# A change to a kernel

A Trainium2 kernel in Tile for eight cores. Each change is traced through the code before it is run; then its result is given, and at the end why.

## The inputs

From the reference program:

~~~python
kernel_name = 'mk_xattn_ffn_d1_seqx_r8_ecbbb5'
~~~

The reference program's inputs, by name, type and shape, before any split over the cores:

~~~text
x: bfloat16 [64, 128, 128]
ctx_768: bfloat16 [64, 77, 96]
L0_xattn_Wq: bfloat16 [128, 1024]
L0_xattn_Wk: bfloat16 [96, 1024]
L0_xattn_Wv: bfloat16 [96, 1024]
L0_xattn_Wo: bfloat16 [1024, 128]
L0_xattn_bo: bfloat16 [128]
L0_ffn_w_gate: bfloat16 [512, 128]
L0_ffn_w_up: bfloat16 [512, 128]
L0_ffn_w_down: bfloat16 [128, 512]
~~~

## The kernel

This version passes the check below.

~~~python
import concourse.bass as bass
import concourse.replica_groups as rg
from concourse import mybir
from concourse.masks import make_identity
BF = mybir.dt.bfloat16
F16 = mybir.dt.float16
F32 = mybir.dt.float32
I32 = mybir.dt.int32
ALU = mybir.AluOpType
ACTF = mybir.ActivationFunctionType
AX = mybir.AxisListType
ET = mybir.EngineType
ALL = ("core_a", "core_b", "hbm")
G = 4
NK = 77
LIMIT = 1e25
RND = 1536.0
def input_shard_spec():
    return {"x": (ALL, None, None), "ctx_768": (ALL, None, None)}
def peer(arm, logical):
    node = arm.node_id_4
    dst = rg.logical_to_physical_core_id(logical % 128, node)
    a = rg.CoreAddress.from_physical(dst)
    return a.pnc, a.rid, rg.get_dma_mask_from_physical(arm.pa.phys, dst)
def arrivals(arm):
    base, node = arm.logical - arm.logical % 8, arm.node_id_4
    me = rg.logical_to_physical_core_id(base % 128, node)
    return sum(
        rg.get_dma_mask_from_physical(rg.logical_to_physical_core_id((base + r) % 128, node), me).bit_count()
        for r in range(1, 8)
    )
def kernel(tc, ins, outs):
    nc = tc.nc
    out = outs[0]
    V, A, P, T, S = nc.vector, nc.scalar, nc.gpsimd, nc.tensor, nc.sync
    from contextlib import ExitStack
    with ExitStack() as es:
        cst = es.enter_context(tc.sbuf_pool(name="cst", bufs=1))
        wk = es.enter_context(tc.sbuf_pool(name="wk", bufs=3))
        ps = es.enter_context(tc.psum_pool(name="ps", bufs=2))
        recv = [cst.tile([128, 7, 256], BF, name=f"recv{g}") for g in range(G)]
        x_sb = cst.tile([128, G, 2, 128], BF, name="x_sb")
        ctx_sb = cst.tile([128, 5, 96], BF, name="ctx_sb")
        wq_sb = cst.tile([128, 1024], BF, name="wq_sb")
        wk_sb = cst.tile([128, 1024], BF, name="wk_sb")
        wv_sb = cst.tile([128, 1024], BF, name="wv_sb")
        wo_sb = cst.tile([128, 8, 128], BF, name="wo_sb")
        bo_sb = cst.tile([128, 128], BF, name="bo_sb")
        wf_sb = cst.tile([128, 3, 512], BF, name="wf_sb")
        x_v = ins["x"].rearrange("(g b) t d -> g (b t) d", g=G).rearrange("g (p j) d -> p g j d", j=2)
        c_v = ins["ctx_768"].rearrange("b k c -> (b k) c")
        S.dma_start(out=x_sb[:, 0:1], in_=x_v[:, 0:1])
        A.dma_start(out=ctx_sb[:, 0:4], in_=c_v[0:512].rearrange("(c p) d -> p c d", p=128))
        A.dma_start(out=ctx_sb[0:104, 4], in_=c_v[512:616])
        S.dma_start(out=wk_sb[0:96], in_=ins["L0_xattn_Wk"][:, :])
        S.dma_start(out=x_sb[:, 1:G], in_=x_v[:, 1:G])
        S.dma_start(out=wq_sb[:], in_=ins["L0_xattn_Wq"][:, :])
        A.dma_start(out=wv_sb[0:96], in_=ins["L0_xattn_Wv"][:, :])
        S.dma_start(out=wo_sb[:], in_=ins["L0_xattn_Wo"].rearrange("(c p) o -> p c o", p=128))
        P.memset(bo_sb[:], 0.0)
        S.dma_start(out=bo_sb[0:1, :], in_=ins["L0_xattn_bo"].rearrange("(o d) -> o d", o=1))
        S.dma_start(out=wf_sb[:, 0], in_=ins["L0_ffn_w_gate"].rearrange("(p c) d -> p (c d)", c=4))
        S.dma_start(out=wf_sb[:, 1], in_=ins["L0_ffn_w_up"].rearrange("(p c) d -> p (c d)", c=4))
        S.dma_start(out=wf_sb[:, 2], in_=ins["L0_ffn_w_down"][:, :])
        idb = cst.tile([128, 128], BF, name="idb")
        make_identity(nc, idb[:])
        idh = cst.tile([128, 128], F16, name="idh")
        one0 = cst.tile([128, 128], BF, name="one0")
        V.memset(one0[:], 1.0)
        onef = cst.tile([128, 128], F32, name="onef")
        P.memset(onef[:], 1.0)
        mhalf = cst.tile([128, G, 2], F32, name="mhalf")
        V.memset(mhalf[:], -0.5)
        wake = cst.tile([128, 1], F32, name="wake")
        A.activation(wake[:], one0[:, 0:1], ACTF.Exp)
        xnT = cst.tile([128, G, 256], BF, name="xnT")
        ctxT = cst.tile([128, 616], BF, name="ctxT")
        V.memset(wk_sb[96:128], 0.0)
        V.memset(wv_sb[96:128], 0.0)
        V.memset(ctxT[96:128], 0.0)
        QT = cst.tile([128, G, 8, 256], BF, name="QT")
        KT = cst.tile([128, G, 8, 154], BF, name="KT")
        VV = cst.tile([128, 8, 16, 66], BF, name="VV")
        V.memset(VV[64:128, 0:2], 0.0)
        ptb = [cst.tile([128, 2, 4, 128], BF, name=f"ptb{i}") for i in range(3)]
        V.memset(ptb[0][64:128], 0.0)
        P.memset(ptb[1][64:128], 0.0)
        P.memset(VV[0:NK, 0:2, :, 64:65], 1.0)
        P.tensor_copy(idh[:], idb[:])
        den = cst.tile([128, 8, 2, 2, 4], F32, name="den")
        x1 = cst.tile([128, G, 2, 128], F32, name="x1")
        wgu = cst.tile([128, 2, 512], BF, name="wgu")
        wd = cst.tile([128, 4, 128], BF, name="wd")
        xo = cst.tile([128, G, 256], BF, name="xo")
        ot = cst.tile([128, G, 8, 2, 2, 64], BF, name="ot")
        mv1 = cst.tile([128, G, 2, 2], F32, name="mv1")
        rs1 = cst.tile([128, G, 2], F32, name="rs1")
        nb1 = cst.tile([128, G, 2], F32, name="nb1")
        def evac(eng, dst, src):
            if eng is A:
                A.copy(dst, src)
            else:
                V.tensor_copy(dst, src)
        def stats(dst, src, nm):
            st = wk.tile([128, 2, 6], F32, name=f"st_{nm}", tag="st")
            for j in range(2):
                V.bn_stats(st[:, j], src[:, j])
            for j in range(2):
                V.bn_aggr(dst[:, j], st[:, j])
        st1 = cst.tile([128, G, 2, 6], F32, name="st1")
        def ln1_stats(g):
            for j in range(2):
                V.bn_stats(st1[:, g, j], x_sb[:, g, j])
            for j in range(2):
                V.bn_aggr(mv1[:, g, j], st1[:, g, j])
        def ln1_rstd(gs):
            V.tensor_scalar(rs1[:, gs], mv1[:, gs, :, 1], 1e-5, None, ALU.add)
            P.tensor_tensor(rs1[:, gs], rs1[:, gs], mhalf[:, gs], ALU.pow)
        def ln1_shift(gs):
            V.scalar_tensor_tensor(nb1[:, gs], mv1[:, gs, :, 0], -1.0, rs1[:, gs], ALU.mult, ALU.mult)
        xns = {}
        def ln1_apply(g, eng):
            xn = wk.tile([128, 2, 128], BF, name=f"xn{g}", tag="xn")
            for j in range(2):
                eng.tensor_scalar(xn[:, j], x_sb[:, g, j], rs1[:, g, j:j + 1], nb1[:, g, j:j + 1], ALU.mult, ALU.add)
            xns[g] = xn
        def ln1_t(g):
            xn = xns.pop(g)
            pt = ps.tile([128, 2, 128], BF, name=f"xt{g}", tag="sm", bufs=3)
            for j in range(2):
                T.transpose(pt[:, j], xn[:, j], idb[:])
            V.tensor_copy(xnT[:, g], pt[:].rearrange("p j t -> p (j t)"))
        def ctx_t():
            pt = ps.tile([96, 616], BF, name="ctxT_ps", tag="sm", bufs=3)
            for c in range(5):
                n = 128 if c < 4 else 104
                T.transpose(pt[:, c * 128:c * 128 + n], ctx_sb[0:n, c], idb[0:n, 0:n])
            A.copy(ctxT[0:96], pt[:])
        def qt(g, c, eng):
            pq = ps.tile([128, 2, 256], F32, name=f"q{g}{c}", tag="sm", bufs=3)
            for i in range(2):
                T.matmul(pq[:, i], wq_sb[:, bass.ts(2 * c + i, 128)], xnT[:, g], start=True, stop=True)
            evac(eng, QT[:, g, 2 * c:2 * c + 2], pq[:])
        def kt(g, c, eng):
            n = 3 if c < 2 else 2
            pk = ps.tile([128, 3, 154], F32, name=f"k{g}{c}", tag="sm", bufs=3)
            for i in range(n):
                T.matmul(pk[:, i], wk_sb[:, bass.ts(3 * c + i, 128)], ctxT[:, g * 154:(g + 1) * 154], start=True, stop=True)
            evac(eng, KT[:, g, 3 * c:3 * c + n], pk[:, 0:n])
        def vv(b, i, eng):
            pv = ps.tile([NK, 512], F32, name=f"v{b}{i}", tag="sm", bufs=3)
            T.matmul(pv[:], ctxT[:, b * NK:(b + 1) * NK], wv_sb[:, bass.ts(i, 512)], start=True, stop=True)
            evac(eng, VV[0:NK, b, 8 * i:8 * i + 8, 0:64], pv[:].rearrange("k (h d) -> k h d", d=64))
        pts, ons, pTs = {}, {}, {}
        sps, oks = {}, {}
        def scores(n):
            b, c = divmod(n, 2)
            g, hb = divmod(b, 2)
            sp = [ps.tile([NK, 4, 128], F32, name=f"s{n}{s}", tag="s", bufs=3) for s in range(2)]
            for i in range(4):
                for s in range(2):
                    pr = 4 * c + i
                    rows = slice(64 * s, 64 * s + 64)
                    T.matmul(
                        sp[s][:, i].rearrange("k (j p) -> k j p", j=2),
                        KT[rows, g, pr, hb * NK:(hb + 1) * NK],
                        QT[rows, g, pr].rearrange("d (j h p) -> d j h p", j=2, h=2)[:, :, hb],
                        start=True, stop=True,
                    )
            sps[n] = sp
        def expo(n, s):
            A.activation(ptb[n % 3][0:NK, s], sps[n][s][:], ACTF.Exp, scale=0.125)
        def heads_mm(n, s):
            b, c = divmod(n, 2)
            pt = ptb[n % 3]
            o = ps.tile([128, 4, 65], F32, name=f"o{n}{s}", tag="o", bufs=2)
            for i in range(4):
                T.matmul(o[:, i], pt[:, s, i], VV[:, b, 2 * (4 * c + i) + s, 0:65], start=True, stop=True)
            V.reciprocal(den[:, b, c, s], o[:, :, 64])
            oks[n, s] = o
        def heads_norm(n, s):
            b, c = divmod(n, 2)
            o = oks.pop((n, s))
            if c == 0 and s == 0:
                ons[b] = wk.tile([128, 2, 4, 2, 64], BF, name=f"on{b}", tag="on")
            V.tensor_tensor(
                ons[b][:, c, :, s], o[:, :, 0:64],
                den[:, b, c, s].unsqueeze(2).to_broadcast([128, 4, 64]), ALU.mult,
            )
            if c == 1 and s == 1:
                g, hb = divmod(b, 2)
                ob = ons.pop(b)
                for j in range(2):
                    S.dma_start_transpose(
                        out=ot[:, g, :, j, hb],
                        in_=ob[64 * j:64 * j + 64].rearrange("p c i s d -> p (c i s d)"),
                    )
        def wo(g):
            y = ps.tile([128, 2, 128], F32, name=f"y{g}", tag="sm", bufs=3)
            for j in range(2):
                for pr in range(8):
                    T.matmul(y[:, j], ot[:, g, pr, j].rearrange("p h t -> p (h t)"), wo_sb[:, pr], start=pr == 0, stop=False)
                T.matmul(y[:, j], one0[:], bo_sb[:], start=False, stop=True)
            V.tensor_tensor(x1[:, g], y[:], x_sb[:, g], ALU.add)
        asum = cst.tile([128, 3], F32, name="asum")
        wm = cst.tile([128, 3], F32, name="wm")
        wr = cst.tile([128, 3], F32, name="wr")
        t1s = []
        def ternary_sum(w):
            V.tensor_reduce(asum[:, w:w + 1], wf_sb[:, w], AX.X, ALU.add, apply_absolute_value=True)
        def ternary_mean():
            msum = ps.tile([128, 3], F32, name="msum", tag="sm", bufs=3)
            T.matmul(msum[:], onef[:], asum[:], start=True, stop=True)
            V.tensor_scalar(wm[:], msum[:], 1.0 / 65536, 1e-5, ALU.mult, ALU.max)
            V.reciprocal(wr[:], wm[:])
            for w in range(3):
                t1 = wk.tile([128, 512], F16, name=f"t1{w}", tag="t1")
                P.tensor_scalar(t1[:], wf_sb[:, w], wr[:, w:w + 1], RND, ALU.mult, ALU.add)
                t1s.append(t1)
        def ternary_clip(w):
            V.tensor_scalar(t1s[w][:], t1s[w][:], RND + 1.0, RND - 1.0, ALU.min, ALU.max)
        def ternary_b(w):
            t1 = t1s[w]
            pw = ps.tile([128, 4, 128], F16, name=f"pw{w}", tag="sm", bufs=3)
            for c in range(4):
                src = t1[:, bass.ts(c, 128)] if w < 2 else t1[:].rearrange("o (p c) -> o c p", c=4)[:, c]
                T.transpose(pw[:, c], src, idh[:])
            dst = wgu[:, w] if w < 2 else wd[:].rearrange("p c o -> p (c o)")
            V.tensor_scalar(dst, pw[:].rearrange("p c o -> p (c o)"), -RND, None, ALU.add)
        hqs, dhs = {}, {}
        mv2 = cst.tile([128, G, 2, 2], F32, name="mv2")
        st2 = cst.tile([128, G, 2, 6], F32, name="st2")
        rs2 = cst.tile([128, G, 2], F32, name="rs2")
        c2 = cst.tile([128, G, 2, 128], F32, name="c2")
        am2 = cst.tile([128, G, 2], F32, name="am2")
        ri2 = cst.tile([128, G, 2], F32, name="ri2")
        f2 = cst.tile([128, G, 2], F32, name="f2")
        dq2 = cst.tile([128, G, 3, 2], F32, name="dq2")
        q2 = cst.tile([128, 8, 128], F16, name="q2")
        def ffn_a(g):
            for j in range(2):
                V.bn_stats(st2[:, g, j], x1[:, g, j])
            for j in range(2):
                V.bn_aggr(mv2[:, g, j], st2[:, g, j])
            V.tensor_scalar(rs2[:, g], mv2[:, g, :, 1], 1e-5, None, ALU.add)
            for j in range(2):
                P.tensor_scalar(c2[:, g, j], x1[:, g, j], -1.0, mv2[:, g, j, 0:1], ALU.mult, ALU.add)
            P.tensor_tensor(rs2[:, g], rs2[:, g], mhalf[:, g], ALU.pow)
        def ffn_b(g):
            V.tensor_reduce(am2[:, g], c2[:, g], AX.X, ALU.max, apply_absolute_value=True)
            V.tensor_tensor(am2[:, g], am2[:, g], rs2[:, g], ALU.mult)
            V.tensor_scalar(am2[:, g], am2[:, g], 1e-5, None, ALU.max)
            V.reciprocal(ri2[:, g], am2[:, g])
            V.scalar_tensor_tensor(f2[:, g], ri2[:, g], -127.0, rs2[:, g], ALU.mult, ALU.mult)
            for w in range(2):
                P.tensor_scalar(dq2[:, g, w], am2[:, g], wm[:, w:w + 1], 1.0 / 127, ALU.mult, ALU.mult)
            P.tensor_scalar(dq2[:, g, 2], ri2[:, g], wr[:, 1:2], 1e-5, ALU.mult, ALU.mult)
        qTs, pus, sgs, hTs = {}, {}, {}, {}
        def quant_x(t):
            g, j = divmod(t, 2)
            P.tensor_scalar(q2[:, t], c2[:, g, j], f2[:, g, j:j + 1], RND, ALU.mult, ALU.add)
        def codes_t(t):
            pq = ps.tile([128, 128], F16, name=f"pq{t}", tag="sm", bufs=3)
            T.transpose(pq[:], q2[:, t], idh[:])
            qT = wk.tile([128, 128], BF, name=f"qT{t}", tag="qT")
            A.activation(qT[:], pq[:], ACTF.Copy, bias=-RND)
            qTs[t] = qT
        def gate_up(t):
            g, j = divmod(t, 2)
            qT = qTs.pop(t)
            pg = ps.tile([128, 512], F32, name=f"pg{t}", tag="s", bufs=3)
            T.matmul(pg[:], qT[:], wgu[:, 0], start=True, stop=True)
            pu = ps.tile([128, 512], F32, name=f"pu{t}", tag="s", bufs=3)
            T.matmul(pu[:], qT[:], wgu[:, 1], start=True, stop=True)
            sg = wk.tile([128, 512], F32, name=f"sg{t}", tag="sg")
            A.activation(sg[:], pg[:], ACTF.Silu, scale=dq2[:, g, 0, j:j + 1])
            pus[t], sgs[t] = pu, sg
        hs, ahs, ths = {}, {}, {}
        def hid_mul(t):
            h = wk.tile([128, 512], F32, name=f"h{t}", tag="h")
            V.tensor_tensor(h[:], sgs.pop(t)[:], pus.pop(t)[:], ALU.mult)
            hs[t] = h
        def hid_max(t):
            ah = wk.tile([128, 1], F32, name=f"ah{t}", tag="ah")
            V.tensor_reduce(ah[:], hs[t][:], AX.X, ALU.max, apply_absolute_value=True)
            ahs[t] = ah
        def hid_floor(t):
            g, j = divmod(t, 2)
            th = wk.tile([128, 1], F32, name=f"th{t}", tag="th")
            V.tensor_scalar(th[:], ahs.pop(t)[:], 1.0 / 127, dq2[:, g, 2, j:j + 1], ALU.mult, ALU.max)
            ths[t] = th
        def hid_q(t):
            g, j = divmod(t, 2)
            th = ths.pop(t)
            fh = wk.tile([128, 1], F32, name=f"fh{t}", tag="fh")
            V.reciprocal(fh[:], th[:])
            hq = wk.tile([128, 512], F16, name=f"hq{t}", tag="hq")
            P.tensor_scalar(hq[:], hs.pop(t)[:], fh[:], RND, ALU.mult, ALU.add)
            dh = wk.tile([128, 1], F32, name=f"dh{t}", tag="dh", bufs=4)
            P.tensor_scalar(dh[:], th[:], dq2[:, g, 1, j:j + 1], wm[:, 2:3], ALU.mult, ALU.mult)
            hqs[t], dhs[t] = hq, dh
        def hidden_t(t):
            hq = hqs.pop(t)
            ph = ps.tile([128, 4, 128], F16, name=f"ph{t}", tag="sm", bufs=3)
            for k in range(4):
                T.transpose(ph[:, k], hq[:, bass.ts(k, 128)], idh[:])
            hT = wk.tile([128, 4, 128], BF, name=f"hT{t}", tag="hTs")
            A.activation(hT[:], ph[:], ACTF.Copy, bias=-RND)
            hTs[t] = hT
        pys = {}
        def down(t):
            hT = hTs.pop(t)
            py = ps.tile([128, 128], F32, name=f"py{t}", tag="o", bufs=2)
            for k in range(4):
                T.matmul(py[:], hT[:, k], wd[:, k], start=k == 0, stop=k == 3)
            pys[t] = py
        def result(t):
            g, j = divmod(t, 2)
            V.scalar_tensor_tensor(xo[:, g, bass.ts(j, 128)], pys.pop(t)[:], dhs.pop(t)[:], x1[:, g, j], ALU.mult, ALU.add)
        gd = cst.tile([128, 2], F32, name="gd")
        gf = cst.tile([1, 2], F32, name="gf")
        gi = cst.tile([1, 1], I32, name="gi")
        def guard():
            V.tensor_reduce(gd[:, 0:1], den[:], AX.XYZW, ALU.max)
            V.tensor_reduce(gd[:, 1:2], den[:], AX.XYZW, ALU.min)
            V.reciprocal(gd[:, 1:2], gd[:, 1:2])
            V.tensor_scalar(gd[:], gd[:], LIMIT, None, ALU.is_le)
            pg = ps.tile([1, 2], F32, name="guard", tag="sm", bufs=3)
            T.matmul(pg[:], onef[:, 0:1], gd[:], start=True, stop=True)
            V.tensor_copy(gf[:], pg[:])
            V.tensor_tensor(gi[:], gf[:, 0:1], gf[:, 1:2], ALU.add)
            return nc.values_load(gi[:], engines=[ET.PE, ET.Activation, ET.DVE, ET.Pool, ET.SP], min_val=0, max_val=256)
        def safe_heads():
            with tc.For_i(0, G) as g:
                with tc.For_i(0, 8) as pr:
                    qz = wk.tile([128, 256], BF, name="qz", tag="qz")
                    V.tensor_copy(qz[:], QT[:, bass.ds(g, 1), bass.ds(pr, 1)].rearrange("d a b t -> d (a b t)"))
                    kz = wk.tile([128, 2, 154], BF, name="kz", tag="kz")
                    V.memset(kz[:], 0.0)
                    for s in range(2):
                        rows = slice(64 * s, 64 * s + 64)
                        V.tensor_copy(kz[rows, s], KT[rows, bass.ds(g, 1), bass.ds(pr, 1)].rearrange("d a b k -> d (a b k)"))
                    for j in range(2):
                        for hb in range(2):
                            nm = f"{j}{hb}"
                            pe = wk.tile([64, 2, NK], BF, name=f"gp{nm}", tag="gp")
                            mx = wk.tile([64, 3, 2], F32, name=f"gm{nm}", tag="gm")
                            for s in range(2):
                                sp = ps.tile([64, NK], F32, name=f"gs{nm}{s}", tag="s", bufs=3)
                                T.matmul(sp[:], qz[:, 128 * j + 64 * hb:128 * j + 64 * hb + 64], kz[:, s, hb * NK:(hb + 1) * NK], start=True, stop=True)
                                V.tensor_reduce(mx[:, 0, s:s + 1], sp[:], AX.X, ALU.max)
                                V.tensor_scalar(mx[:, 0, s:s + 1], mx[:, 0, s:s + 1], -0.125, None, ALU.mult)
                                A.activation(pe[:, s], sp[:], ACTF.Exp, scale=0.125, bias=mx[:, 0, s:s + 1])
                            V.tensor_reduce(mx[:, 1], pe[:], AX.X, ALU.add)
                            V.reciprocal(mx[:, 2], mx[:, 1])
                            pq = ps.tile([NK, 2, 64], BF, name=f"gt{nm}", tag="sm", bufs=3)
                            for s in range(2):
                                T.transpose(pq[:, s], pe[:, s], idb[0:64, 0:64])
                            pt = wk.tile([NK, 2, 64], BF, name=f"gq{nm}", tag="gq")
                            V.tensor_copy(pt[:], pq[:])
                            o = ps.tile([64, 2, 64], F32, name=f"go{nm}", tag="o", bufs=2)
                            for s in range(2):
                                vh = VV[0:NK, bass.ds(2 * g + hb, 1), bass.ds(2 * pr + s, 1), 0:64].rearrange("k a b e -> k (a b e)")
                                T.matmul(o[:, s], pt[:, s], vh, start=True, stop=True)
                            on = wk.tile([64, 2, 64], BF, name=f"gn{nm}", tag="gn")
                            for s in range(2):
                                V.tensor_scalar(on[:, s], o[:, s], mx[:, 2, s:s + 1], None, ALU.mult)
                            po = ps.tile([128, 64], BF, name=f"gr{nm}", tag="sm", bufs=3)
                            T.transpose(po[:], on[:].rearrange("t s e -> t (s e)"), idb[0:64, 0:64])
                            V.tensor_copy(ot[:, bass.ds(g, 1), bass.ds(pr, 1), j, hb].rearrange("d a b t -> d (a b t)"), po[:])
        warm = ps.tile([128, 8, 128], BF, name="warm", tag="sm", bufs=3)
        for i in range(24):
            T.transpose(warm[:, i % 8], idb[:], idb[:])
        es.enter_context(tc.manual_schedule(engines={ET.PE, ET.Activation, ET.DVE, ET.Pool}))
        nop = lambda: None
        ln1_stats(0)
        ln1_rstd(slice(0, 1))
        ln1_stats(1)
        ctx_t()
        kt(0, 0, A)
        kt(0, 1, A)
        kt(0, 2, A)
        ln1_shift(slice(0, 1))
        ln1_apply(0, V)
        ln1_t(0)
        vv(0, 0, A)
        ln1_stats(2)
        qt(0, 0, V)
        qt(0, 1, A)
        scores(0)
        expo(0, 0)
        expo(0, 1)
        ln1_stats(3)
        ln1_rstd(slice(1, G))
        qt(0, 2, V)
        vv(0, 1, A)
        qt(0, 3, V)
        ln1_shift(slice(1, G))
        ln1_apply(1, P)
        P.memset(ptb[2][64:128], 0.0)
        ln1_apply(2, P)
        ln1_apply(3, P)
        for b in range(2, 8):
            P.memset(VV[64:128, b], 0.0)
            P.memset(VV[0:NK, b, :, 64:65], 1.0)
        units = [[] for n in range(16)]
        units[0] = [lambda: vv(1, 0, A), lambda: vv(1, 1, V)]
        for g in range(1, G):
            units[4 * g - 4] += [lambda g=g: (ln1_t(g), kt(g, 0, A))][:1]
            units[4 * g - 3] += [lambda g=g: kt(g, 1, A), lambda g=g: qt(g, 0, V), lambda g=g: qt(g, 1, A)]
            units[4 * g - 2] += [lambda g=g: kt(g, 2, A), lambda g=g: qt(g, 2, V), lambda g=g: qt(g, 3, A)]
            units[4 * g - 1] += [lambda g=g: vv(2 * g, 0, A), lambda g=g: vv(2 * g, 1, V)]
            units[4 * g] += [lambda g=g: vv(2 * g + 1, 0, A), lambda g=g: vv(2 * g + 1, 1, V)]
        fill = [[] for n in range(16)]
        for w in range(3):
            fill[2 + w].append(lambda w=w: ternary_sum(w))
            fill[6 + w].append(lambda w=w: ternary_clip(w))
        units[12] += [lambda: ternary_b(0)]
        units[13] += [nop, lambda: ternary_b(1), nop]
        fill[13] += [lambda: wo(2)]
        units[14] += [lambda: ternary_b(2), nop, nop]
        units[15] += [nop, nop, nop]
        fill[5].append(ternary_mean)
        fill[5].append(lambda: wo(0))
        fill[9].append(lambda: wo(1))
        for g in range(G - 1):
            fill[4 * g + 6].append(lambda g=g: ffn_a(g))
            fill[4 * g + 7].append(lambda g=g: ffn_b(g))
        fill[13] += [lambda: quant_x(0), lambda: quant_x(1)]
        for n in range(16):
            u = units[n] + [nop] * 3
            if n < 15:
                scores(n + 1)
                expo(n + 1, 0)
            u[0]()
            heads_mm(n, 0)
            if n < 15:
                expo(n + 1, 1)
            u[1]()
            heads_norm(n, 0)
            heads_mm(n, 1)
            u[2]()
            for f in u[3:] + fill[n]:
                f()
            heads_norm(n, 1)
        A.activation(wake[:], wake[:], ACTF.Silu)
        quant_x(2)
        quant_x(3)
        ok = guard()
        with tc.If(ok < 256, preferred_fallthrough_block=False):
            safe_heads()
            for g in range(G - 1):
                wo(g)
                ffn_a(g)
                ffn_b(g)
            for t in range(4):
                quant_x(t)
        codes_t(0)
        codes_t(1)
        gate_up(0)
        codes_t(2)
        gate_up(1)
        hid_mul(0)
        o_v = out.rearrange("(r g b) t d -> g r (b t) d", r=8, g=G).rearrange("g r (p j) d -> g p r (j d)", j=2)
        with tc.collective(replica_groups=[list(range(8))], shared_outs=[r[:] for r in recv], sems=G) as cc:
            def send(g):
                for arm in tc.SwitchCoreId([ET.Pool, ET.SP]):
                    rank = arm.logical % 8
                    if rank == 0:
                        S.dma_start(out=o_v[g, :, 0], in_=xo[:, g])
                        cc.wait_entry_barrier(synchronizes=[recv[g][:]])
                        cc.wait_inc(cc.sems[g], arrivals(arm), acquire=[recv[g][:]])
                        S.dma_start(out=o_v[g, :, 1:8], in_=recv[g][:])
                    else:
                        pnc, rid, mask = peer(arm, arm.logical - rank)
                        cc.remote_dma(recv[g][:, rank - 1], xo[:, g], remote_sem=cc.sems[g],
                                      pid=pnc, routing_id=rid, dma_engine_mask=mask)
            for t in range(10):
                if t == 1:
                    wo(3)
                    ffn_a(3)
                if t == 2:
                    ffn_b(3)
                if t < 8:
                    hid_max(t)
                if t + 4 < 8:
                    quant_x(t + 4)
                if t + 3 < 8:
                    codes_t(t + 3)
                if t + 2 < 8:
                    gate_up(t + 2)
                if t >= 2:
                    down(t - 2)
                if t + 1 < 8:
                    hid_mul(t + 1)
                if t < 8:
                    hid_floor(t)
                if t >= 2:
                    result(t - 2)
                if t < 8:
                    hid_q(t)
                if 1 <= t < 9:
                    hidden_t(t - 1)
                if t >= 3 and t % 2:
                    send((t - 3) // 2)
~~~

## The check

Each version is built for the chip and then run in the instruction-level simulator with its race detector on. The run must end, and the outputs must be finite and agree with the reference within bounds. A version can fail by a data race, a semaphore race, a deadlock, NaN or inf, wrong values, a read of memory that it has not written, or a refusal by the build. The simulator fills memory that was never written with NaN and refuses most reads of bytes that still belong to an earlier tile. Tile gives a tile its slot at its first write; tiles of one tag take their slots in the order in which the code first writes them, while other ready work may be reordered; a deadlock over slots is found when the kernel is built.

## Change 1, to the kernel above

~~~diff
--- before.py
+++ after.py
@@ -57,8 +57,7 @@
         S.dma_start(out=wq_sb[:], in_=ins["L0_xattn_Wq"][:, :])
         A.dma_start(out=wv_sb[0:96], in_=ins["L0_xattn_Wv"][:, :])
         S.dma_start(out=wo_sb[:], in_=ins["L0_xattn_Wo"].rearrange("(c p) o -> p c o", p=128))
-        P.memset(bo_sb[:], 0.0)
-        S.dma_start(out=bo_sb[0:1, :], in_=ins["L0_xattn_bo"].rearrange("(o d) -> o d", o=1))
+        S.dma_start(out=bo_sb[:], in_=ins["L0_xattn_bo"].rearrange("(o d) -> o d", o=1).to_broadcast([128, 128]))
         S.dma_start(out=wf_sb[:, 0], in_=ins["L0_ffn_w_gate"].rearrange("(p c) d -> p (c d)", c=4))
         S.dma_start(out=wf_sb[:, 1], in_=ins["L0_ffn_w_up"].rearrange("(p c) d -> p (c d)", c=4))
         S.dma_start(out=wf_sb[:, 2], in_=ins["L0_ffn_w_down"][:, :])
@@ -195,13 +194,18 @@
                         out=ot[:, g, :, j, hb],
                         in_=ob[64 * j:64 * j + 64].rearrange("p c i s d -> p (c i s d)"),
                     )
-        def wo(g):
-            y = ps.tile([128, 2, 128], F32, name=f"y{g}", tag="sm", bufs=3)
-            for j in range(2):
-                for pr in range(8):
-                    T.matmul(y[:, j], ot[:, g, pr, j].rearrange("p h t -> p (h t)"), wo_sb[:, pr], start=pr == 0, stop=False)
-                T.matmul(y[:, j], one0[:], bo_sb[:], start=False, stop=True)
-            V.tensor_tensor(x1[:, g], y[:], x_sb[:, g], ALU.add)
+        xb = cst.tile([128, G, 2, 128], F32, name="xb")
+        def bias(g):
+            for j in range(2):
+                P.tensor_tensor(xb[:, g, j], x_sb[:, g, j], bo_sb[:], ALU.add)
+        ys = {}
+        def wo_mm(g, j):
+            if j == 0:
+                ys[g] = ps.tile([128, 2, 128], F32, name=f"y{g}", tag="sm", bufs=3)
+            for pr in range(8):
+                T.matmul(ys[g][:, j], ot[:, g, pr, j].rearrange("p h t -> p (h t)"), wo_sb[:, pr], start=pr == 0, stop=pr == 7)
+        def wo_add(g):
+            V.tensor_tensor(x1[:, g], ys.pop(g)[:], xb[:, g], ALU.add)
         asum = cst.tile([128, 3], F32, name="asum")
         wm = cst.tile([128, 3], F32, name="wm")
         wr = cst.tile([128, 3], F32, name="wr")
@@ -212,6 +216,7 @@
             msum = ps.tile([128, 3], F32, name="msum", tag="sm", bufs=3)
             T.matmul(msum[:], onef[:], asum[:], start=True, stop=True)
             V.tensor_scalar(wm[:], msum[:], 1.0 / 65536, 1e-5, ALU.mult, ALU.max)
+        def ternary_mean2():
             V.reciprocal(wr[:], wm[:])
             for w in range(3):
                 t1 = wk.tile([128, 512], F16, name=f"t1{w}", tag="t1")
@@ -237,24 +242,33 @@
         f2 = cst.tile([128, G, 2], F32, name="f2")
         dq2 = cst.tile([128, G, 3, 2], F32, name="dq2")
         q2 = cst.tile([128, 8, 128], F16, name="q2")
-        def ffn_a(g):
-            for j in range(2):
-                V.bn_stats(st2[:, g, j], x1[:, g, j])
-            for j in range(2):
-                V.bn_aggr(mv2[:, g, j], st2[:, g, j])
-            V.tensor_scalar(rs2[:, g], mv2[:, g, :, 1], 1e-5, None, ALU.add)
-            for j in range(2):
-                P.tensor_scalar(c2[:, g, j], x1[:, g, j], -1.0, mv2[:, g, j, 0:1], ALU.mult, ALU.add)
-            P.tensor_tensor(rs2[:, g], rs2[:, g], mhalf[:, g], ALU.pow)
-        def ffn_b(g):
-            V.tensor_reduce(am2[:, g], c2[:, g], AX.X, ALU.max, apply_absolute_value=True)
-            V.tensor_tensor(am2[:, g], am2[:, g], rs2[:, g], ALU.mult)
-            V.tensor_scalar(am2[:, g], am2[:, g], 1e-5, None, ALU.max)
-            V.reciprocal(ri2[:, g], am2[:, g])
-            V.scalar_tensor_tensor(f2[:, g], ri2[:, g], -127.0, rs2[:, g], ALU.mult, ALU.mult)
-            for w in range(2):
-                P.tensor_scalar(dq2[:, g, w], am2[:, g], wm[:, w:w + 1], 1.0 / 127, ALU.mult, ALU.mult)
-            P.tensor_scalar(dq2[:, g, 2], ri2[:, g], wr[:, 1:2], 1e-5, ALU.mult, ALU.mult)
+        qT2 = cst.tile([128, 8, 128], BF, name="qT2")
+        def ln2(g):
+            def stat():
+                for j in range(2):
+                    V.bn_stats(st2[:, g, j], x1[:, g, j])
+            def aggr():
+                for j in range(2):
+                    V.bn_aggr(mv2[:, g, j], st2[:, g, j])
+            def eps():
+                V.tensor_scalar(rs2[:, g], mv2[:, g, :, 1], 1e-5, None, ALU.add)
+                for j in range(2):
+                    P.tensor_scalar(c2[:, g, j], x1[:, g, j], -1.0, mv2[:, g, j, 0:1], ALU.mult, ALU.add)
+                P.tensor_tensor(rs2[:, g], rs2[:, g], mhalf[:, g], ALU.pow)
+            def amax():
+                V.tensor_reduce(am2[:, g], c2[:, g], AX.X, ALU.max, apply_absolute_value=True)
+            def scale():
+                V.tensor_tensor(am2[:, g], am2[:, g], rs2[:, g], ALU.mult)
+            def floor():
+                V.tensor_scalar(am2[:, g], am2[:, g], 1e-5, None, ALU.max)
+            def recip():
+                V.reciprocal(ri2[:, g], am2[:, g])
+            def factor():
+                V.scalar_tensor_tensor(f2[:, g], ri2[:, g], -127.0, rs2[:, g], ALU.mult, ALU.mult)
+                for w in range(2):
+                    P.tensor_scalar(dq2[:, g, w], am2[:, g], wm[:, w:w + 1], 1.0 / 127, ALU.mult, ALU.mult)
+                P.tensor_scalar(dq2[:, g, 2], ri2[:, g], wr[:, 1:2], 1e-5, ALU.mult, ALU.mult)
+            return [stat, aggr, eps, amax, scale, floor, recip, factor]
         qTs, pus, sgs, hTs = {}, {}, {}, {}
         def quant_x(t):
             g, j = divmod(t, 2)
@@ -262,16 +276,13 @@
         def codes_t(t):
             pq = ps.tile([128, 128], F16, name=f"pq{t}", tag="sm", bufs=3)
             T.transpose(pq[:], q2[:, t], idh[:])
-            qT = wk.tile([128, 128], BF, name=f"qT{t}", tag="qT")
-            A.activation(qT[:], pq[:], ACTF.Copy, bias=-RND)
-            qTs[t] = qT
+            A.activation(qT2[:, t], pq[:], ACTF.Copy, bias=-RND)
         def gate_up(t):
             g, j = divmod(t, 2)
-            qT = qTs.pop(t)
             pg = ps.tile([128, 512], F32, name=f"pg{t}", tag="s", bufs=3)
-            T.matmul(pg[:], qT[:], wgu[:, 0], start=True, stop=True)
+            T.matmul(pg[:], qT2[:, t], wgu[:, 0], start=True, stop=True)
             pu = ps.tile([128, 512], F32, name=f"pu{t}", tag="s", bufs=3)
-            T.matmul(pu[:], qT[:], wgu[:, 1], start=True, stop=True)
+            T.matmul(pu[:], qT2[:, t], wgu[:, 1], start=True, stop=True)
             sg = wk.tile([128, 512], F32, name=f"sg{t}", tag="sg")
             A.activation(sg[:], pg[:], ACTF.Silu, scale=dq2[:, g, 0, j:j + 1])
             pus[t], sgs[t] = pu, sg
@@ -317,19 +328,22 @@
         def result(t):
             g, j = divmod(t, 2)
             V.scalar_tensor_tensor(xo[:, g, bass.ts(j, 128)], pys.pop(t)[:], dhs.pop(t)[:], x1[:, g, j], ALU.mult, ALU.add)
-        gd = cst.tile([128, 2], F32, name="gd")
-        gf = cst.tile([1, 2], F32, name="gf")
+        gd = cst.tile([128, 4], F32, name="gd")
         gi = cst.tile([1, 1], I32, name="gi")
-        def guard():
-            V.tensor_reduce(gd[:, 0:1], den[:], AX.XYZW, ALU.max)
-            V.tensor_reduce(gd[:, 1:2], den[:], AX.XYZW, ALU.min)
-            V.reciprocal(gd[:, 1:2], gd[:, 1:2])
+        def guard_part(i):
+            part = den[:, 0:7] if i == 0 else den[:, 7:8]
+            V.tensor_reduce(gd[:, i:i + 1], part, AX.XYZW, ALU.max)
+            V.tensor_reduce(gd[:, 2 + i:3 + i], part, AX.XYZW, ALU.min)
+        def guard_flags():
+            V.reciprocal(gd[:, 2:4], gd[:, 2:4])
+        def guard_sum():
             V.tensor_scalar(gd[:], gd[:], LIMIT, None, ALU.is_le)
-            pg = ps.tile([1, 2], F32, name="guard", tag="sm", bufs=3)
-            T.matmul(pg[:], onef[:, 0:1], gd[:], start=True, stop=True)
-            V.tensor_copy(gf[:], pg[:])
-            V.tensor_tensor(gi[:], gf[:, 0:1], gf[:, 1:2], ALU.add)
-            return nc.values_load(gi[:], engines=[ET.PE, ET.Activation, ET.DVE, ET.Pool, ET.SP], min_val=0, max_val=256)
+            pg = ps.tile([1, 1], F32, name="guard", tag="sm", bufs=3)
+            for i in range(4):
+                T.matmul(pg[:], onef[:, 0:1], gd[:, i:i + 1], start=i == 0, stop=i == 3)
+            V.tensor_copy(gi[:], pg[:])
+        def guard_load():
+            return nc.values_load(gi[:], engines=[ET.PE, ET.Activation, ET.DVE, ET.Pool, ET.SP], min_val=0, max_val=512)
         def safe_heads():
             with tc.For_i(0, G) as g:
                 with tc.For_i(0, 8) as pr:
@@ -387,14 +401,14 @@
         ln1_stats(2)
         qt(0, 0, V)
         qt(0, 1, A)
+        qt(0, 2, V)
         scores(0)
         expo(0, 0)
+        qt(0, 3, A)
         expo(0, 1)
         ln1_stats(3)
         ln1_rstd(slice(1, G))
-        qt(0, 2, V)
-        vv(0, 1, A)
-        qt(0, 3, V)
+        vv(0, 1, V)
         ln1_shift(slice(1, G))
         ln1_apply(1, P)
         P.memset(ptb[2][64:128], 0.0)
@@ -403,58 +417,75 @@
         for b in range(2, 8):
             P.memset(VV[64:128, b], 0.0)
             P.memset(VV[0:NK, b, :, 64:65], 1.0)
+            if b % 2:
+                bias(b // 2)
         units = [[] for n in range(16)]
         units[0] = [lambda: vv(1, 0, A), lambda: vv(1, 1, V)]
         for g in range(1, G):
-            units[4 * g - 4] += [lambda g=g: (ln1_t(g), kt(g, 0, A))][:1]
+            units[4 * g - 4] += [lambda g=g: (ln1_t(g), kt(g, 0, A))]
             units[4 * g - 3] += [lambda g=g: kt(g, 1, A), lambda g=g: qt(g, 0, V), lambda g=g: qt(g, 1, A)]
             units[4 * g - 2] += [lambda g=g: kt(g, 2, A), lambda g=g: qt(g, 2, V), lambda g=g: qt(g, 3, A)]
-            units[4 * g - 1] += [lambda g=g: vv(2 * g, 0, A), lambda g=g: vv(2 * g, 1, V)]
+            units[4 * g - 1] += [lambda g=g: vv(2 * g, 0, A), lambda g=g: vv(2 * g, 1, V), nop]
             units[4 * g] += [lambda g=g: vv(2 * g + 1, 0, A), lambda g=g: vv(2 * g + 1, 1, V)]
-        fill = [[] for n in range(16)]
-        for w in range(3):
-            fill[2 + w].append(lambda w=w: ternary_sum(w))
-            fill[6 + w].append(lambda w=w: ternary_clip(w))
         units[12] += [lambda: ternary_b(0)]
         units[13] += [nop, lambda: ternary_b(1), nop]
-        fill[13] += [lambda: wo(2)]
-        units[14] += [lambda: ternary_b(2), nop, nop]
+        units[14] += [nop, lambda: ternary_b(2), nop]
         units[15] += [nop, nop, nop]
-        fill[5].append(ternary_mean)
-        fill[5].append(lambda: wo(0))
-        fill[9].append(lambda: wo(1))
+        later = [(2, lambda: ternary_sum(0)), (3, lambda: ternary_sum(1)), (4, lambda: ternary_sum(2))]
+        bias(0)
         for g in range(G - 1):
-            fill[4 * g + 6].append(lambda g=g: ffn_a(g))
-            fill[4 * g + 7].append(lambda g=g: ffn_b(g))
-        fill[13] += [lambda: quant_x(0), lambda: quant_x(1)]
+            later += [(4 * g + 5, lambda g=g: wo_mm(g, 0)), (4 * g + 5, lambda g=g: wo_mm(g, 1)), (4 * g + 6, lambda g=g: wo_add(g))]
+            if g == 0:
+                later += [(6, ternary_mean), (6, ternary_mean2)]
+            later += [(4 * g + 6, f) for f in ln2(g)]
+            if g == 1:
+                later += [(11, lambda w=w: ternary_clip(w)) for w in range(3)]
+            if g == 1:
+                later += [(12, lambda: quant_x(0)), (12, lambda: quant_x(1)), (13, lambda: quant_x(2)), (13, lambda: quant_x(3))]
+        later += [(14, lambda: guard_part(0))]
+        def slot(n):
+            if later and later[0][0] <= n:
+                later.pop(0)[1]()
         for n in range(16):
-            u = units[n] + [nop] * 3
+            u = units[n]
             if n < 15:
                 scores(n + 1)
                 expo(n + 1, 0)
             u[0]()
             heads_mm(n, 0)
+            slot(n)
             if n < 15:
                 expo(n + 1, 1)
             u[1]()
             heads_norm(n, 0)
+            slot(n)
             heads_mm(n, 1)
+            slot(n)
             u[2]()
-            for f in u[3:] + fill[n]:
-                f()
+            if n == 15:
+                guard_part(1)
+                while later:
+                    slot(n)
+                    if len(later) == 3:
+                        guard_flags()
+                    if len(later) == 1:
+                        guard_sum()
             heads_norm(n, 1)
+            slot(n)
         A.activation(wake[:], wake[:], ACTF.Silu)
-        quant_x(2)
-        quant_x(3)
-        ok = guard()
-        with tc.If(ok < 256, preferred_fallthrough_block=False):
+        ok = guard_load()
+        with tc.If(ok < 512, preferred_fallthrough_block=False):
             safe_heads()
             for g in range(G - 1):
-                wo(g)
-                ffn_a(g)
-                ffn_b(g)
+                wo_mm(g, 0)
+                wo_mm(g, 1)
+                wo_add(g)
+                for f in ln2(g):
+                    f()
             for t in range(4):
                 quant_x(t)
+            A.activation(wake[:], wake[:], ACTF.Silu)
+        A.activation(wake[:], wake[:], ACTF.Silu)
         codes_t(0)
         codes_t(1)
         gate_up(0)
@@ -476,13 +507,18 @@
                         cc.remote_dma(recv[g][:, rank - 1], xo[:, g], remote_sem=cc.sems[g],
                                       pid=pnc, routing_id=rid, dma_engine_mask=mask)
             for t in range(10):
-                if t == 1:
-                    wo(3)
-                    ffn_a(3)
+                if t == 0:
+                    wo_mm(3, 0)
+                    wo_mm(3, 1)
+                    wo_add(3)
+                    late = ln2(3)
+                    late.pop(0)()
                 if t == 2:
-                    ffn_b(3)
+                    late.pop(0)()
                 if t < 8:
                     hid_max(t)
+                if t < 2:
+                    late.pop(0)()
                 if t + 4 < 8:
                     quant_x(t + 4)
                 if t + 3 < 8:
@@ -493,8 +529,12 @@
                     down(t - 2)
                 if t + 1 < 8:
                     hid_mul(t + 1)
+                if t < 2:
+                    late.pop(0)()
                 if t < 8:
                     hid_floor(t)
+                if t < 2:
+                    late.pop(0)()
                 if t >= 2:
                     result(t - 2)
                 if t < 8:
~~~

### Trace

1. The hunks in order.
   - `bo_sb` loses its memset and is filled by one broadcast DMA.
   - `wo` splits into `wo_mm(g, j)` and `wo_add(g)`. The PSUM tile `y{g}` (tag "sm", bufs 3) now lives between them. A new F32 tile `xb` holds x plus bias, made on Pool.
   - `ternary_mean` is cut in two.
   - `ffn_a`/`ffn_b` become the eight closures of `ln2(g)`.
   - `qT2` replaces the pool tile `qT`.
   - The guard is split: `gd` grows to [128, 4], four matmuls go into a [1, 1] PSUM tile, and the bound becomes 512.
   - The order around `scores(0)` and the `bias` calls changes.
   - `fill` becomes the queue `later`, drained by `slot(n)`. Units lose their padding.
   - The tail pops `late`.

2. Bias. `in_=ins["L0_xattn_bo"]...to_broadcast([128, 128])` repeats the source only. The Trainium skill's DMA rules let a source repeat (a broadcast); it is the destination that must name each element once. `P.tensor_tensor(xb[:, g, j], x_sb[:, g, j], bo_sb[:], ALU.add)` has all operands in SBUF, legal for Pool. `bias(0)` runs before the main loop, and `bias(1)`, `bias(2)`, `bias(3)` run at b = 3, 5, 7, so every `xb[:, g]` is written before its `wo_add`. The dropped `one0` by `bo_sb` matmul is replaced by this sum, and `stop=pr == 7` closes the group.

3. Are `u[0]`, `u[1]`, `u[2]` always present without the padding? n = 0 has two vv and the ln1_t/kt lambda: 3. n = 1 and 2 have 3 each. n = 3 has two vv and `nop`: 3. n = 4 and 8 have two vv plus the next group's lambda: 3. n = 12 has two vv and `ternary_b(0)`: 3. n = 13, 14 and 15 have 3. No index error.

4. Start order. `scores(0)` reads QT pairs 0 to 3, from `qt(0,0)` and `qt(0,1)`. `scores(1)` reads pairs 4 to 7, from `qt(0,2)` and `qt(0,3)`, both issued before the n = 0 pass. Closed by `QT[:, g, 2 * c:2 * c + 2]`.

5. Queue by hand. Each n calls `slot(n)` four times: after `heads_mm(n, 0)`, after `heads_norm(n, 0)`, after `heads_mm(n, 1)` and after `heads_norm(n, 1)`.
   - n = 2, 3, 4: the three ternary sums.
   - n = 5: wo_mm(0,0), wo_mm(0,1).
   - n = 6: wo_add(0), ternary_mean, ternary_mean2, stat.
   - n = 7: aggr, eps, amax, scale.
   - n = 8: floor, recip, factor.
   - n = 9: wo_mm(1,0), wo_mm(1,1).
   - n = 10: wo_add(1), stat, aggr, eps.
   - n = 11: amax, scale, floor, recip.
   - n = 12: factor, clip 0, clip 1, then `u[2]` = ternary_b(0), then clip 2.
   - n = 13: quant_x(0) to quant_x(3).
   - n = 14: wo_mm(2,0), wo_mm(2,1), wo_add(2), stat.
   - n = 15: aggr, eps, amax before `u[2]`.

   ternary_b(1) at n = 13 and ternary_b(2) at n = 14 follow their clips. quant_x(0) to (3) follow both factors.

6. Could the longer life of `y0` starve tag "sm"? It is first written at n = 5 slot 1. Before `wo_add(0)` at n = 6 slot 1, `qt(2,0,V)`, `qt(2,1,A)` and `kt(2,2,A)` are written: three tiles while y0 holds one of three slots. With slots taken from whatever is free, `kt(2,2)` takes the slot of an evacuated tile. The evacuation of `qt(2,0)` precedes it in DVE order and needs nothing later on PE. A strict ring would put `kt(2,2)` behind `wo_add(0)`, and DVE reaches that only after the reciprocal of `heads_mm(6, 0)`, which is later on PE. Tile draws slots from a free pool, so no cycle follows. y1 has the same shape, and y2 meets only ternary_b(2). A small doubt remains.

7. The guard at n = 15. The last append, after the group loop, is `later += [(14, lambda: guard_part(0))]`, so it stands at the tail of the queue. After the three slots of n = 15 the queue holds scale, floor, recip, factor and guard_part(0): five entries. `guard_part(1)` then runs directly and writes `gd[:, 1:2]` and `gd[:, 3:4]`. The while loop follows:
   - `slot` pops scale, length 4.
   - `slot` pops floor, length 3: `guard_flags()` runs.
   - `slot` pops recip, length 2.
   - `slot` pops factor, length 1: `guard_sum()` runs.
   - `slot` pops guard_part(0), length 0.

8. Who has written `gd[:, 2:3]` when `V.reciprocal(gd[:, 2:4], gd[:, 2:4])` runs? `guard_part(i)` writes columns i and 2 + i, so column 2 comes only from `guard_part(0)`, and column 0 likewise. No memset of `gd` exists. Might `guard_part(0)` have been popped earlier? `slot` always pops index 0, and `guard_part(0)` is the final element. Lengths 3 and 1 are both non-zero, so it is still queued at both calls whatever the count before. Nor can the scheduler move it ahead: DVE is inside `tc.manual_schedule(engines={...ET.DVE...})`, and no dependency could turn a later write into an earlier producer. So the reciprocal reads a column never written, which the simulator holds as NaN. `V.tensor_scalar(gd[:], ..., ALU.is_le)` in `guard_sum` then reads unwritten column 0 as well.

9. Consequences if the run went on. The first reciprocal yields NaN in column 2. If the comparisons of NaN give 0, the sum falls below 512 and the safe path is taken, which would leave finite outputs. The read itself comes first.

10. Remaining places. The `guard` PSUM tile accumulates four one-column matmuls, `start=i == 0`, and `V.tensor_copy(gi[:], pg[:])` casts to I32 in SBUF: legal. Space grows by 4096 bytes for `xb` and 2048 for `qT2`, less the 768 of `qT`: small. In the tail, stat, aggr, eps and amax run at t = 0, scale, floor and recip at t = 1, and factor at t = 2, before `quant_x(6)` in the same trip. `gate_up(6)` at t = 4 reads `dq2` after that. `qT2[:, t]` is written by `codes_t(t)` before each `gate_up(t)`.

11. Weighing. The one certain fault, on every schedule, is the guard order: `guard_flags` and `guard_sum` read columns 2 and 0 of `gd` before `guard_part(0)` writes them. A slot cycle over `y0` is only possible under ring allocation, which the free pool contradicts. NaN on the way is a symptom of the same unwritten read. The forecast is that the version fails by a read of never-written memory.

Verdict before the run: it reads memory that it has not written, or goes out of bounds (chance of passing: 4 in 100).

### Result

The version read memory that it had not written, or went out of bounds.

~~~text
concourse.bass_interp.WorkerFailure: Worker process crashed during simulation: 1 (exit code 1), 2 (exit code 1), 3 (exit code 1), 4 (exit code 1), 5 (exit code 1), 6 (exit code 1), 7 (exit code 1), 8 (exit code 1)
Worker 1 raised RuntimeError: Attempt to read data for sbuf tensor gd_181 (id: 56) accessed memory that's partially uninitialized
(The other workers' errors are in this exception's `raised`, and on stderr.)
~~~

## Trying a fix

Step 8 of the trace found this fault: gd_181 in the message is the tile gd, and "partially uninitialized" fits gd[:, 2:4], where column 3 is written and column 2 is not. guard_part(0) must leave the queue before guard_flags; ahead of the eight ln2(2) entries it does so at n = 14.

~~~diff
--- before.py
+++ after.py
@@ -443,5 +443,5 @@
             if g == 1:
                 later += [(12, lambda: quant_x(0)), (12, lambda: quant_x(1)), (13, lambda: quant_x(2)), (13, lambda: quant_x(3))]
-        later += [(14, lambda: guard_part(0))]
+        later.insert(-8, (14, lambda: guard_part(0)))
         def slot(n):
             if later and later[0][0] <= n:
~~~

guard_part(0) now runs in the fourth slot of n = 14, after batches 0 to 6 of den were written by n = 13. At the while loop amax, scale, floor, recip and factor remain, so lengths 3 and 1 still trigger flags and sum, with all four columns of gd written. No tile or space is added and PSUM order is unchanged. The tail and the 512 bound recount cleanly; a fault hidden after the guard is the remaining risk. Chance of passing: 90 in 100.

The patched version passed the check.

The pass agrees with the recounted queue order, which the run does not print; the patched version was not run on a chip. It cures the fault: `guard_part(0)` now writes columns 0 and 2 of `gd` before `guard_flags()` and `guard_sum()` read them. The patch writes no wait of its own and no part of the change is lost, but each `ln2(2)` entry moves one place later in the queue. A direct call of `guard_part(0)` before `guard_part(1)` would also do by the code.

## Why change 1 failed

`slot` pops from the front and does not look ahead, so a producer appended last runs after every call that is triggered at a non-zero length. This rule comes from the queue code. Before the change `guard()` made both reductions over all of `den`, then the reciprocal and the comparison, in one function body.

By the code a chip would be harmed: the guard would judge leftover bytes instead of batches 0 to 6, so it could skip a needed `safe_heads()` or take it needlessly (not run).

The trace in hindsight. Steps 7 and 8 decided it, and both hold. Step 6's doubt over `y0` is settled for the build: the patched version keeps that tile's place in the code and is not refused. Step 6's free-pool argument rested on how slots are drawn, not on a printed line of the kernel. Step 9's comparison of NaN giving 0 was a stated condition, not run. No second fault showed in the run.

To carry over. When calls are triggered by the remaining length of a work queue, write out the queue's contents at each trigger and check that every producer of the bytes read has already run, by a pop or by a direct call, above all one appended last.
